# A change to a kernel

A Trainium2 kernel in raw Bass. Each change is traced through the code before it is run; then its result is given, and at the end why.

## The reference

~~~python
import numpy as np
import jax
import jax.numpy as jnp
def _softmax(x, axis=-1):
    return jax.nn.softmax(x, axis=axis)
def _gelu(x):
    return jax.nn.gelu(x, approximate=True)
def _silu(x):
    return jax.nn.silu(x)
def _sigmoid(x):
    return jax.nn.sigmoid(x)
def _layernorm(x, axis=-1, eps=1e-05):
    m = jnp.mean(x, axis=axis, keepdims=True)
    v = jnp.var(x, axis=axis, keepdims=True)
    return (x - m) / jnp.sqrt(v + eps)
def _scatter_add(tgt, idx, src, axis=0):
    return tgt.at[idx].add(src)
def _segment_sum(src, seg, n):
    return jax.ops.segment_sum(src, seg, n)
kernel_name = 'mk_adj_resnorm_d1_adj_r2_75c012'
def setup_inputs(seed: int=0):
    np.random.seed(seed)
    _w = jnp.asarray
    def _rec_inputs():
        import jax
        import jax.numpy as jnp
        _gk = jax.random.key(seed)
        x = 0.0002279 + 0.9999 * jax.random.normal(jax.random.fold_in(_gk, 1), (8192, 128), jnp.float32)
        _a = jax.random.bernoulli(jax.random.fold_in(_gk, 2), 0.000488281, (8192, 8192))
        adj = _a.astype(jnp.int32)
        return (x, adj)
    x, adj = _rec_inputs()
    def _L0_gnn_setup():
        import jax, jax.numpy as jnp
        import numpy as np
        N = 4096
        IN_F = 128
        OUT_F = 128
        ALPHA = 0.2
        NEG_FILL = -9000000000000000.0
        key = jax.random.key(seed)
        k_adj, k_h, k_w, k_a = jax.random.split(key, 4)
        adj = jax.random.randint(k_adj, (N, N), 0, 2, dtype=jnp.int32)
        h = jax.random.normal(k_h, (N, IN_F), dtype=jnp.float32)
        W = jax.random.normal(k_w, (IN_F, OUT_F), dtype=jnp.float32) * (2.0 / (IN_F + OUT_F)) ** 0.5
        a = jax.random.normal(k_a, (2 * OUT_F, 1), dtype=jnp.float32) * (2.0 / (2 * OUT_F + 1)) ** 0.5
        return {'adj': adj, 'h': h, 'W': W, 'a': a}
    _L0_gnn_all = _L0_gnn_setup()
    _L0_gnn_in = {k: v for k, v in _L0_gnn_all.items() if k in ('W', 'a')}
    del _L0_gnn_all
    return {'x': x, 'adj': adj, 'L0_gnn_W': _L0_gnn_in['W'], 'L0_gnn_a': _L0_gnn_in['a']}
def reference(x, adj, L0_gnn_W, L0_gnn_a):
    import jax
    import jax.numpy as jnp
    def _L0_gnn_ref(adj, h, W, a):
        import jax, jax.numpy as jnp
        import numpy as np
        N = 4096
        IN_F = 128
        OUT_F = 128
        ALPHA = 0.2
        NEG_FILL = -9000000000000000.0
        Wh = h @ W
        Wh1 = Wh @ a[:OUT_F, :]
        Wh2 = Wh @ a[OUT_F:, :]
        e = jax.nn.leaky_relu(Wh1 + Wh2.T, ALPHA)
        attention = jnp.where(adj > 0, e, jnp.float32(NEG_FILL))
        attention = jax.nn.softmax(attention, axis=1)
        h_prime = attention @ Wh
        return jax.nn.elu(h_prime)
    x = _layernorm(x + _L0_gnn_ref(adj, x, L0_gnn_W, L0_gnn_a), axis=-1)
    return x
_drawn_inputs = setup_inputs
def setup_inputs(seed=0):
    import zlib
    import numpy as np
    out = dict(_drawn_inputs(seed))
    spreads = {}
    factors = {}
    for name, (base, spread) in spreads.items():
        noise = np.random.default_rng([zlib.crc32(name.encode()), seed]).standard_normal(out[name].shape)
        drawn = base * np.exp(spread * noise) if base else spread * noise
        out[name] = jnp.asarray(drawn.astype(out[name].dtype))
    for name, factor in factors.items():
        out[name] = (out[name] * factor).astype(out[name].dtype)
    return out
~~~

## The kernel

This version passes the check below. Parts that the changes do not touch are left out, as marked.

~~~python
import math
from contextlib import ExitStack
import concourse.bass as bass
from concourse import mybir
ALU = mybir.AluOpType
ACT = mybir.ActivationFunctionType
AX = mybir.AxisListType
F32 = mybir.dt.float32
BF16 = mybir.dt.bfloat16
I32 = mybir.dt.int32
U32 = mybir.dt.uint32
RMAX = bass.bass_isa.ReduceOp.max
P = 128
ALPHA = 0.2
EPS = 1e-05
def gat_norm(nc, adj_t, x_t, x, w, w_t, a_t, out):
    N, F = x.shape
    NT = N // P
    CH = 4
    CJ = NT // CH
    TG = 4
    NG = NT // TG
    DC = 2
    DJ = NT // DC
    DS = CH // DC
    RA = 4
    RM = 4
    WB = 16
    WJ = P // WB
    WN = NT * WJ
    KW = 16
    ND = 5
    NA = KW - ND
    NX = 8
    NS = NA + NX
    FV = F + 1
    FX = F + 2
    XD = 8
    SPREAD = 80.0
    FAR = 1e30
    TINY = 1e-37
    UNIT = float(WN)
    SIGN = float(WN << (WB - 1))
    FLOOR = -2.0 * SIGN
    STEP = N // WB
    BACK = float(STEP * (WB - 1) + STEP * (127 + WN.bit_length() - 1))
    NONE = 2.0 * N
    batches = [list(range(TG * g, TG * g + TG)) for g in range(NG - 1)]
    batches += [[NT - 4, NT - 3], [NT - 2], [NT - 1]]
    NB = len(batches)
    group = [b[0] // TG for b in batches]
    local = [slice(b[0] % TG, b[0] % TG + len(b)) for b in batches]
    size = [len(b) for b in batches]
    latest = [b[-1] for b in batches]
    mine = [sum(size[k] for k in range(n % 4, n + 1, 4)) for n in range(NB)]
    parts = [[t for t in (b[:2], b[2:]) if t] for b in batches]
    part_at = [sum(len(p) for p in parts[:n]) for n in range(NB)]
    with ExitStack() as ctx:
        def sb(name, shape, dt=F32):
            return ctx.enter_context(nc.sbuf_tensor(name, shape, dt))
        def sem(name):
            return ctx.enter_context(nc.semaphore(name))
        adj_ring = sb("adj_ring", [P, RA, DJ, P], I32)
        mask_ring = sb("mask_ring", [P, RM, CJ, P], BF16)
        vals = sb("vals", [P, NT, FX])
        stage = sb("stage", [P, N])
# ... lines 67 to 74 left out
        eps_sb = sb("eps_sb", [P, 1])
# ... lines 76 to 146 left out
        expd = sb("expd", [P, TG, F])
        res = sb("res", [P, TG, F])
        stats = sb("stats", [P, TG, 6])
        mdif = sb("mdif", [P, TG, 1])
        msum = sb("msum", [P, TG, 1])
        vsum = sb("vsum", [P, TG, 1])
        mean = sb("mean", [P, TG, 1])
        sdev = sb("sdev", [P, TG, 1])
        rstd = sb("rstd", [P, TG, 1])
        y_out = sb("y_out", [P, 2, TG, F])
        psum = ctx.enter_context(nc.psum_tensor("psum", [P, 8, 512], F32))
        table = nc.dram_tensor("table", [N + 1, FX], F32, kind="Internal").ap()
        table_rows = table[0:N].rearrange("(p t) f -> p t f", t=NT)
        GB = 2 * TG * (ND + 1) * FX
        found = stage[:, 0:GB].rearrange("p (b t s f) -> p b t s f", b=2, t=TG, s=ND + 1)
        s_small = sem("s_small")
        s_xt = [sem(f"s_xt{r}") for r in range(XD)]
        s_adj = [sem(f"s_adj{r}") for r in range(RA)]
        s_const = sem("s_const")
# ... lines 166 to 211 left out
        s_w = sem("s_w")
        s_mac = sem("s_mac")
        s_acc = sem("s_acc")
        s_head = sem("s_head")
        s_neg = sem("s_neg")
        s_exp = sem("s_exp")
        s_full = sem("s_full")
        s_stat = sem("s_stat")
        s_var = sem("s_var")
        s_sd = sem("s_sd")
        s_rstd = sem("s_rstd")
        s_xin = [sem(f"s_xin{k}") for k in range(2)]
        s_xused = sem("s_xused")
        s_y = sem("s_y")
        s_out = [sem(f"s_out{k}") for k in range(2)]
        s_fin = sem("s_fin")
        s_ft = sem("s_ft")
        s_flag = sem("s_flag")
        c_epi = sem("c_epi")
        c_neg = sem("c_neg")
# ... lines 232 to 266 left out
        XC = N // XD
        WF = 3
        fills = [(j, min(WF, NT - j)) for j in range(0, NT, WF)]
        def wh_bank(k):
            return 4 + k % 4
        def out_stores(n):
            return sum(1 for k in range(n) if group[k] % 2 == group[n] % 2 and group[k] < group[n])
        def list_bank(n):
            return 1 if n == NB - 1 else (4, 7)[n % 2]
        def sum_at(n, lt):
            if n == NB - 1:
                return psum[:, 0, 0:FV]
            return psum[:, 5 + lt // 2, (lt % 2) * FV:(lt % 2 + 1) * FV]
        block = ctx.enter_context(nc.Block())
        @block.sync
        def _(sp):
            sp.dma_start(w_tr[:, :], w_t).then_inc(s_small, 16)
            sp.dma_start(a_sb[:, :], a_t).then_inc(s_small, 16)
            sp.dma_start(w_ext[:, 0:F], w).then_inc(s_small, 16)
            for r in range(XD):
                sp.dma_start(stage[:, r * XC:(r + 1) * XC], x_t[:, r * XC:(r + 1) * XC]).then_inc(s_xt[r], 16)
            def rows(g):
                if g >= 2:
                    sp.wait_ge(s_xused, g - 1)
                sp.dma_start(x_in[:, g % 2], x_rows[:, TG * g:TG * g + TG, :]).then_inc(s_xin[g % 2], 16)
            for m in range(NT * DC):
                slot = m % RA
                if m >= RA:
                    sp.wait_ge(s_mask, DS * (m - RA + 1))
                sp.dma_start(adj_ring[:, slot].rearrange("p q i -> p (q i)"), adj_t[m]).then_inc(s_adj[slot], 16)
                if m % (TG * DC) == 3 * DC - 1 and m >= TG * DC:
                    rows(m // (TG * DC) - 1)
            rows(NG - 1)
            sp.wait_ge(s_flag, 1)
            with sp.If(sp.value_load(wide[0:1, 0:1]) > 0):
                sp.wait_ge(s_y, NB)
                sp.wait_ge(s_fin, 1)
                sp.dma_start(c_xtile, x_t[:, 0:P]).then_inc(c_xt, 16)
                with sp.Fori(1, NT) as jt:
                    sp.wait_ge(c_wh, jt)
                    sp.dma_start(c_xtile, x_t[:, bass.ds(jt * P, P)]).then_inc(c_xt, 16)
                sp.wait_ge(c_whsb, NT)
                with sp.Fori(0, NT) as g:
                    sp.dma_start(c_xcols, x_t[:, bass.ds(g * P, P)]).then_inc(c_xg, 16)
                    sp.dma_start(x_in[:, 0, 0, :], x_rows[:, bass.ds(g, 1), :].rearrange("p o f -> p (o f)")
                                 ).then_inc(c_xin, 16)
                    for sweep in range(2):
                        with sp.Fori(0, DC) as c:
                            sp.dma_start(adj_ring[:, 0].rearrange("p q i -> p (q i)"),
                                         adj_t[bass.ds(g * DC + c, 1)].rearrange("o p n -> (o p) n")
                                         ).then_inc(c_adj, 16)
                            sp.wait_ge(c_seen, (g * 2 + sweep) * DC + c + 1)
                            sp.sem_inc(c_passed, 1)
                    sp.wait_ge(c_y, g + 1)
                    sp.dma_start(out_rows[:, bass.ds(g, 1), :].rearrange("p o f -> p (o f)"), y_out[:, 0, 0, :]
                                 ).then_inc(c_out, 16)
                    sp.wait_ge(c_out, g * 16 + 16)
                    sp.sem_inc(c_passed, 1)
        @block.gpsimd
        def _(pool):
# ... lines 327 to 337 left out
            nc.gpsimd.iota(code[:, :, 0:1].rearrange("p t o -> p (t o)"), pattern=[[0, NT]], base=1,
                           channel_multiplier=1, allow_small_or_imprecise_dtypes=True).then_inc(s_pool, 1)
            pool.wait_ge(s_pool, 4)
            nc.gpsimd.affine_select(out=ident[:, :], in_=ident[:, :], compare_op=ALU.not_equal, fill=1.0, base=0,
                                    pattern=[[-1, P]], channel_multiplier=1).then_inc(s_pool, 1)
            nc.gpsimd.affine_select(out=upper[:, :], in_=upper[:, :], compare_op=ALU.is_gt, fill=0.0, base=0,
                                    pattern=[[1, P]], channel_multiplier=-1).then_inc(s_pool, 1)
            pool.wait_ge(s_wh, len(fills))
            pool.wait_ge(s_xsum, XD)
            nc.gpsimd.memset(stage[:, 0:GB], 0.0).then_inc(s_clean, 1)
            for k in range(4):
                pool.wait_ge(s_vals, 4 * (k + 1))
                pool.dma_start(table_rows[:, 16 * k:16 * k + 16, :], vals[:, 16 * k:16 * k + 16, :]
                               ).then_inc(s_table, 16)
            pool.wait_ge(s_whm, 2)
            pool.wait_ge(s_const, 4)
            pool.dma_start(table[N:N + 1], mean_row[:, :]).then_inc(s_table, 16)
            pool.wait_ge(s_table, 16 * 5)
            pool.wait_ge(s_clean, 1)
            for n in range(NB):
                k = group[n] % 2
                pool.wait_ge(s_idx, 2 * n + 2)
                if group[n] >= 2:
                    pool.wait_ge(s_acc, group[n] - 1)
                for t in range(local[n].start, local[n].stop):
                    for s in range(ND):
                        nc.gpsimd.indirect_dma_start(
                            out=found[:, k, t, s, :], out_offset=None, in_=table,
                            in_offset=bass.IndirectOffsetOnAxis(ap=nbr_i[:, k, t, s:s + 1], axis=0),
                            bounds_check=N, oob_is_err=False).then_inc(s_near[n % 4], 16)
                pool.wait_ge(s_idx_o, n + 1)
                for t in range(local[n].start, local[n].stop):
                    nc.gpsimd.indirect_dma_start(
                        out=found[:, k, t, ND, :], out_offset=None, in_=table,
                        in_offset=bass.IndirectOffsetOnAxis(ap=over_i[:, k, t:t + 1], axis=0),
                        bounds_check=N, oob_is_err=False).then_inc(s_far[n % 4], 16)
            pool.wait_ge(s_flag, 1)
            with pool.If(pool.value_load(wide[0:1, 0:1]) > 0):
                with pool.Fori(0, NT) as g:
                    pool.wait_ge(c_mx, g + 1)
                    pool.sem_inc(c_passed, 1)
                    nc.gpsimd.partition_all_reduce(c_rowmax, c_high, P, RMAX).then_inc(c_row, 1)
        @block.scalar
        def _(act):
            def sign(n):
                m = n // DS
                act.wait_ge(s_adj[m % RA], m // RA * 16 + 16)
                if n >= RM:
                    act.wait_ge(s_pack, n - RM + 1)
                nc.scalar.activation(mask_ring[:, n % RM].rearrange("p q i -> p (q i)"),
                                     adj_ring[:, m % RA, n % DS * CJ:(n % DS + 1) * CJ].rearrange("p q i -> p (q i)"),
                                     ACT.Sign, bias=half[:, :]).then_inc(s_mask, 1)
            def exp_h(n):
                act.wait_ge(s_neg, n + 1)
                nc.scalar.activation(expd[:, local[n], :], neg[:, local[n], :], ACT.Exp).then_inc(s_exp, 1)
            def sqrt_var(n):
                act.wait_ge(s_var, n + 1)
                nc.scalar.activation(sdev[:, local[n], :], vsum[:, local[n], :], ACT.Sqrt, bias=eps_sb[:, :]
                                     ).then_inc(s_sd, 1)
            def store(n):
                act.wait_ge(s_y, n + 1)
                act.dma_start(out_rows[:, batches[n][0]:batches[n][-1] + 1, :], y_out[:, group[n] % 2, local[n], :]
                              ).then_inc(s_out[group[n] % 2], 16)
            act.wait_ge(s_const, 1)
            for n in range(6):
                sign(n)
            act.wait_ge(s_clip, 1)
            nc.scalar.activation(gam[:, :], clip[:, :], ACT.Exp, scale=-(1 - ALPHA)).then_inc(s_gam, 1)
            nc.scalar.activation(vals[:, :, F + 1], vals[:, :, F], ACT.Exp, bias=tmax[:, 1:2],
                                 scale=1 - ALPHA).then_inc(s_beta, 1)
            act.wait_ge(s_beta, 1)
            nc.scalar.activation(vals[:, :, F], vals[:, :, F], ACT.Exp, bias=tmax[:, 2:3],
                                 scale=ALPHA).then_inc(s_beta, 1)
            for it in range(NT):
                for n in range(it * CH, it * CH + CH):
                    if n >= 6:
                        sign(n)
                for b in range(NB):
                    if latest[b] + 10 == it:
                        store(b)
                    if latest[b] + 9 == it:
                        sqrt_var(b)
                    if latest[b] + 8 == it:
                        exp_h(b)
            n = NB - 1
            sqrt_var(n - 4)
            store(n - 4)
            exp_h(n - 3)
            sqrt_var(n - 3)
            exp_h(n - 2)
            exp_h(n - 1)
            store(n - 3)
            sqrt_var(n - 2)
            exp_h(n)
            sqrt_var(n - 1)
            store(n - 2)
            sqrt_var(n)
            store(n - 1)
            store(n)
            for k in range(2):
                act.wait_ge(s_out[k], 16 * sum(1 for n in range(NB) if group[n] % 2 == k))
            act.sem_inc(s_fin, 1)
            act.wait_ge(s_flag, 1)
            with act.If(act.value_load(wide[0:1, 0:1]) > 0):
                with act.Fori(0, NT) as g:
                    with act.Fori(0, NT) as jt:
                        act.wait_ge(c_d, g * NT + jt + 1)
                        nc.scalar.activation(c_prob, c_diff, ACT.Exp).then_inc(c_p, 1)
                    act.wait_ge(c_neg, g + 1)
                    nc.scalar.activation(expd[:, 0:1, :], neg[:, 0:1, :], ACT.Exp).then_inc(c_exp, 1)
                    act.wait_ge(c_var, g + 1)
                    nc.scalar.activation(sdev[:, 0:1, :], vsum[:, 0:1, :], ACT.Sqrt, bias=eps_sb[:, :],
                                         scale=1.0 / F).then_inc(c_sd, 1)
        @block.vector
        def _(dve):
            nc.vector.memset(half[:, :], -0.5).then_inc(s_const, 1)
            nc.vector.memset(eps_sb[:, :], EPS).then_inc(s_const, 1)
            nc.vector.memset(ones[:, :], 1.0).then_inc(s_const, 1)
            nc.vector.memset(mean_row[:, F:FX], 1.0).then_inc(s_const, 1)
# ... lines 457 to 460 left out
            nc.vector.tensor_scalar(pack_sum[:, :], pack_id[:, :], float(WJ * (WB - 1)), UNIT / 2, ALU.is_equal,
                                    ALU.mult).then_inc(s_pk, 1)
            for k in range(1, WB):
                nc.vector.tensor_scalar(pack_tmp[:, :], pack_id[:, :], float(WJ * (WB - 1 - k)), UNIT / 2 * 2.0 ** k,
                                        ALU.is_equal, ALU.mult).then_inc(s_pk, 1)
                dve.wait_ge(s_pk, 2 * k + 1)
                nc.vector.tensor_tensor(pack_sum[:, :], pack_sum[:, :], pack_tmp[:, :], ALU.add).then_inc(s_pk, 1)
# ... lines 468 to 473 left out
            for k, (j, nj) in enumerate(fills):
# ... lines 475 to 477 left out
                if k % 2 == 1 and k // 2 < XD:
                    r = k // 2
                    dve.wait_ge(s_xt[r], 16)
                    nc.vector.tensor_reduce(xsums[:, r:r + 1], stage[:, r * XC:(r + 1) * XC], AX.X,
                                            ALU.add).then_inc(s_xsum, 1)
            dve.wait_ge(s_whsb, len(fills))
            nc.vector.tensor_reduce(tmax_p[:, :], vals[:, :, F], AX.X, ALU.max).then_inc(s_tp, 1)
            dve.wait_ge(s_xsum, XD)
            nc.vector.tensor_reduce(xsum[:, :], xsums[:, :], AX.X, ALU.add).then_inc(s_xsum, 1)
            dve.wait_ge(s_xsum, XD + 1)
            nc.vector.tensor_scalar(xmean[:, :], xsum[:, 0:1].to_broadcast([P, P]), 1.0 / N, None,
                                    ALU.mult).then_inc(s_xsum, 1)
            dve.wait_ge(s_tpt, 1)
            nc.vector.tensor_reduce(tmax_1[:, :], psum[0:1, 6, 0:P], AX.X, ALU.max).then_inc(s_t1, 1)
            dve.wait_ge(s_tb, 1)
            nc.vector.tensor_scalar(tmax[:, 1:2], psum[:, 7, 0:1], -(1 - ALPHA), None, ALU.mult).then_inc(s_tmax, 1)
            nc.vector.tensor_scalar(tmax[:, 2:3], psum[:, 7, 0:1], -ALPHA, None, ALU.mult).then_inc(s_tmax, 1)
            nc.vector.tensor_copy(tmax[:, 0:1], psum[:, 7, 0:1]).then_inc(s_tmax, 1)
            dve.wait_ge(s_tmax, 3)
# ... lines 497 to 520 left out
            def words(it):
                t = it % TG
                rows = psum[:, it % 4, :]
                dve.wait_ge(s_pack, it * CH + CH)
                nc.vector.max(out=word[:, t, 0:8], in_=rows).then_inc(s_top, 1)
                dve.wait_ge(s_top, it * 2 + 1)
                nc.vector.match_replace(out=left[:, :], in_to_replace=word[:, t, 0:8], in_values=rows,
                                        imm_value=FLOOR).then_inc(s_seen, 1)
                dve.wait_ge(s_seen, it + 1)
                nc.vector.max(out=word[:, t, 8:16], in_=left[:, :]).then_inc(s_top, 1)
            DEC = 23
# ... lines 532 to 534 left out
                def level(k):
                    bits = rest[k][:, ts, :].bitcast(I32)
                    nc.vector.tensor_scalar(expo[k][:, ts, :], bits, 23, None,
                                            ALU.logical_shift_right).then_inc(s_dec, 1)
                    nc.vector.tensor_scalar(lead[k][:, ts, :], bits, 0x7F800000, None,
                                            ALU.bitwise_and).then_inc(s_dec, 1)
                def strip(k):
                    nc.vector.tensor_tensor(rest[k + 1][:, ts, :], rest[k][:, ts, :],
                                            lead[k][:, ts, :].bitcast(F32), ALU.subtract).then_inc(s_dec, 1)
                def second(k):
                    nc.vector.scalar_tensor_tensor(out=more[:, ts, k - 1, :], in0=expo[k][:, ts, :],
                                                   scalar=float(STEP), in1=base[:, ts, :], op0=ALU.mult,
                                                   op1=ALU.subtract).then_inc(s_dec, 1)
# ... lines 548 to 618 left out
            def positions(n):
                T, ts = size[n], local[n]
                dve.wait_ge(s_pos, n + 1)
                nc.vector.tensor_scalar(pos[:, ts], psum[:, list_bank(n), ts], float(NA - 1), None,
                                        ALU.add).then_inc(s_posb, 1)
                dve.wait_ge(s_count, n + 1)
                dve.wait_ge(s_posb, 3 * n + 1)
                nc.vector.scalar_tensor_tensor(out=pos_x[:, ts], in0=pos[:, ts], scalar=float(NX - NA),
                                               in1=count[:, ts], op0=ALU.add, op1=ALU.add).then_inc(s_posb, 1)
                for t in range(ts.start, ts.stop):
                    nc.vector.tensor_scalar(onehot[:, t, :], iota_pos[:, :], pos[:, t:t + 1], None, ALU.is_equal)
                dve.wait_ge(s_posb, 3 * n + 2)
                for t in range(ts.start, ts.stop):
                    op = nc.vector.tensor_scalar(onehot_x[:, t, :], iota_pos[:, 0:P + NX - 1], pos_x[:, t:t + 1], None,
                                                 ALU.is_equal)
                op.then_inc(s_onehot, 1)
                nc.vector.tensor_tensor(pos_end[:, ts], pos[:, ts], extra[:, ts], ALU.add).then_inc(s_posb, 1)
                dve.wait_ge(s_posb, 3 * n + 3)
                if n:
                    dve.wait_ge(s_full, n)
                nc.vector.tensor_tensor(f_over[:, 0:T], f_over[:, 0:T], pos_end[:, ts], ALU.max).then_inc(s_full, 1)
            def listed(n):
                ts, g2 = local[n], group[n] % 2
                dve.wait_ge(s_over, n + 1)
                nc.vector.tensor_copy(over[:, g2, ts, :], psum[:, list_bank(n), 8:8 + TG * 6].rearrange(
                    "p (t k) -> p t k", k=6)[:, ts, :]).then_inc(s_oe, 1)
                dve.wait_ge(s_oe, 3 * n + 1)
                nc.vector.scalar_tensor_tensor(out=over_i[:, g2, ts], in0=over[:, g2, ts, 0], scalar=NONE,
                                               in1=over[:, g2, ts, 1], op0=ALU.add, op1=ALU.add).then_inc(s_idx_o, 1)
                nc.vector.tensor_tensor(over_g[:, ts], over[:, g2, ts, 3], over[:, g2, ts, 4],
                                        ALU.add).then_inc(s_oe, 1)
                dve.wait_ge(s_oe, 3 * n + 2)
                nc.vector.tensor_tensor(over_gam[:, g2, ts], over_g[:, ts], over[:, g2, ts, 5],
                                        ALU.add).then_inc(s_oe, 1)
            def spreads(n):
                T, ts, g2 = size[n], local[n], group[n] % 2
                tiles = slice(batches[n][0], batches[n][-1] + 1)
                dve.wait_ge(s_near[n % 4], 16 * ND * mine[n])
                nc.vector.tensor_tensor(wgt_all[:, ts, :], found[:, g2, ts, 0:ND, FV],
                                        gam[:, tiles].unsqueeze(2).to_broadcast([P, T, ND]),
                                        ALU.max).then_inc(s_wall, 1)
                dve.wait_ge(s_far[n % 4], 16 * mine[n])
                dve.wait_ge(s_oe, 3 * n + 3)
                nc.vector.tensor_tensor(over_w[:, ts], over_gam[:, g2, ts], found[:, g2, ts, ND, FV],
                                        ALU.max).then_inc(s_ow, 1)
                dve.wait_ge(s_wall, n + 1)
                nc.vector.tensor_tensor(wgt[:, ts, :], wgt_all[:, ts, :], near[:, g2, ts, :],
                                        ALU.mult).then_inc(s_w, 1)
                dve.wait_ge(s_ow, n + 1)
                for t in range(ts.start, ts.stop):
                    op = nc.vector.tensor_scalar(spread[:, t, :], iota_row[:, :], over[:, g2, t, 2:3],
                                                 over_w[:, t:t + 1], ALU.is_equal, ALU.mult)
                op.then_inc(s_spread, 1)
            def summed(n, p):
                g2, m0 = group[n] % 2, (part_at[n] + p) * ND
                if p == 0:
                    dve.wait_ge(s_w, n + 1)
                    dve.wait_ge(s_prod, n + 1)
                for s in range(ND):
                    for it in parts[n][p]:
                        t = it % TG
                        so_far = acc[:, t, :] if s else sum_at(n, t)
                        op = nc.vector.scalar_tensor_tensor(out=acc[:, t, :], in0=found[:, g2, t, s, 0:FV],
                                                            scalar=wgt[:, t, s:s + 1], in1=so_far, op0=ALU.mult,
                                                            op1=ALU.add)
                    op.then_inc(s_mac, 1)
                    dve.wait_ge(s_mac, m0 + s + 1)
                if p == len(parts[n]) - 1:
                    dve.sem_inc(s_acc, 1)
            def head(n):
                ts, k, g = local[n], size[n], group[n]
                nc.vector.tensor_scalar(den[:, ts, :], acc[:, ts, F:FV], TINY, None, ALU.max).then_inc(s_head, 1)
                dve.wait_ge(s_head, 3 * n + 1)
                nc.vector.reciprocal(rden[:, ts, :], den[:, ts, :]).then_inc(s_head, 1)
                dve.wait_ge(s_head, 3 * n + 2)
                nc.vector.tensor_tensor(agg[:, ts, :], acc[:, ts, 0:F], rden[:, ts, :].to_broadcast([P, k, F]),
                                        ALU.mult).then_inc(s_head, 1)
                dve.wait_ge(s_head, 3 * n + 3)
                nc.vector.tensor_scalar(neg[:, ts, :], agg[:, ts, :], 0.0, None, ALU.min).then_inc(s_neg, 1)
                dve.wait_ge(s_xin[g % 2], 16 * (g // 2 + 1))
                nc.vector.scalar_tensor_tensor(out=agg[:, ts, :], in0=agg[:, ts, :], scalar=0.0,
                                               in1=x_in[:, g % 2, ts, :], op0=ALU.max, op1=ALU.add
                                               ).then_inc(s_xused, 1)
            def spans(n):
                ts, t0 = local[n], 7 * n
                dve.wait_ge(s_xused, n + 1)
                dve.wait_ge(s_exp, n + 1)
                if group[n]:
                    dve.wait_ge(s_y, group[n])
                nc.vector.scalar_tensor_tensor(out=res[:, ts, :], in0=expd[:, ts, :], scalar=-1.0, in1=agg[:, ts, :],
                                               op0=ALU.add, op1=ALU.add).then_inc(s_stat, 1)
                dve.wait_ge(s_stat, t0 + 1)
                for t in range(ts.start, ts.stop):
                    op = nc.vector.bn_stats(stats[:, t, :], res[:, t, :])
                op.then_inc(s_stat, 1)
                dve.wait_ge(s_stat, t0 + 2)
                nc.vector.tensor_tensor(mdif[:, ts, :], stats[:, ts, 1:2], stats[:, ts, 4:5],
                                        ALU.subtract).then_inc(s_stat, 1)
                nc.vector.tensor_tensor(msum[:, ts, :], stats[:, ts, 1:2], stats[:, ts, 4:5],
                                        ALU.add).then_inc(s_stat, 1)
                nc.vector.tensor_tensor(vsum[:, ts, :], stats[:, ts, 2:3], stats[:, ts, 5:6],
                                        ALU.add).then_inc(s_stat, 1)
                dve.wait_ge(s_stat, t0 + 3)
                nc.vector.scalar_tensor_tensor(out=mdif[:, ts, :], in0=mdif[:, ts, :], scalar=0.25,
                                               in1=mdif[:, ts, :], op0=ALU.mult, op1=ALU.mult).then_inc(s_stat, 1)
                dve.wait_ge(s_stat, t0 + 4)
                nc.vector.tensor_scalar(mean[:, ts, :], msum[:, ts, :], 0.5, None, ALU.mult).then_inc(s_stat, 1)
                dve.wait_ge(s_stat, t0 + 6)
                nc.vector.scalar_tensor_tensor(out=vsum[:, ts, :], in0=vsum[:, ts, :], scalar=1.0 / F,
                                               in1=mdif[:, ts, :], op0=ALU.mult, op1=ALU.add).then_inc(s_var, 1)
            def normed(n):
                ts = local[n]
                dve.wait_ge(s_sd, n + 1)
                nc.vector.reciprocal(rstd[:, ts, :], sdev[:, ts, :]).then_inc(s_rstd, 1)
                dve.wait_ge(s_rstd, n + 1)
                dve.wait_ge(s_stat, 7 * n + 7)
                if out_stores(n):
                    dve.wait_ge(s_out[group[n] % 2], 16 * out_stores(n))
                for t in range(ts.start, ts.stop):
                    op = nc.vector.tensor_scalar(y_out[:, group[n] % 2, t, :], res[:, t, :], mean[:, t, 0:1],
                                                 rstd[:, t, 0:1], ALU.subtract, ALU.mult)
                op.then_inc(s_y, 1)
            def flags():
                dve.wait_ge(s_flags, 4 + 3 * NB)
                dve.wait_ge(s_full, NB)
                dve.wait_ge(s_low, 1)
                for k, tile in enumerate((low, f_rest, f_wide, f_more, f_over)):
                    nc.vector.tensor_reduce(f_all[:, k:k + 1], tile[:, :], AX.X, ALU.max).then_inc(s_low, 1)
                dve.wait_ge(s_low, 6)
                for k, top in enumerate((0.5, UNIT, UNIT - SIGN, 0.5 - N, float(P + NA - 0.5))):
                    nc.vector.tensor_scalar(f_is[:, k:k + 1], f_all[:, k:k + 1], top, None,
                                            ALU.is_ge).then_inc(s_low, 1)
                dve.wait_ge(s_low, 11)
                nc.vector.tensor_reduce(f_one[:, :], f_is[:, :], AX.X, ALU.max).then_inc(s_low, 1)
            for it in range(NT):
                words(it)
                for b in range(NB):
                    if it == NT - 1 and latest[b] == it:
                        decode(b)
                for b in range(NB):
                    if latest[b] + 9 == it:
                        normed(b)
                    if latest[b] + 8 == it:
                        spans(b)
                    if latest[b] + 7 == it:
                        summed(b, 1)
                        head(b)
                    if latest[b] + 6 == it:
                        summed(b, 0)
                    if latest[b] + 5 == it:
                        spreads(b)
                    if latest[b] + 2 == it:
                        listed(b)
                    if latest[b] + 1 == it:
                        positions(b)
                    if latest[b] == it and it < NT - 1:
                        decode(b)
            n = NB - 1
            positions(n)
            listed(n - 1)
            spreads(n - 3)
            listed(n)
            normed(n - 4)
            summed(n - 3, 0)
            summed(n - 3, 1)
            head(n - 3)
            flags()
            spreads(n - 2)
            summed(n - 2, 0)
            spans(n - 3)
            head(n - 2)
            spreads(n - 1)
            summed(n - 1, 0)
            head(n - 1)
            normed(n - 3)
            spans(n - 2)
            spreads(n)
            summed(n, 0)
            head(n)
            spans(n - 1)
            normed(n - 2)
            dve.wait_ge(s_ft, 1)
            nc.vector.tensor_reduce(wide[:, :], psum[0:1, 2, 0:P], AX.X, ALU.max).then_inc(s_flag, 1)
            spans(n)
            normed(n - 1)
            normed(n)
            dve.wait_ge(s_flag, 1)
            with dve.If(dve.value_load(wide[0:1, 0:1]) > 0):
                with dve.Fori(0, NT) as jt:
                    dve.wait_ge(c_wh, jt + 1)
                    nc.vector.tensor_copy(vals[:, bass.ds(jt, 1), :].rearrange("p o f -> p (o f)"),
                                          psum[:, 0, 0:FX]).then_inc(c_whsb, 1)
                dve.wait_ge(c_whsb, NT)
                nc.vector.tensor_copy(t_col[:, :], vals[:, :, F]).then_inc(c_set, 1)
                dve.wait_ge(c_set, 1)
                nc.vector.memset(vals[:, :, F:FV], 1.0).then_inc(c_set, 1)
                with dve.Fori(0, NT) as g:
# ... lines 816 to 821 left out
                    with dve.Fori(0, DC) as c:
                        dve.wait_ge(c_adj, ((g * 2) * DC + c) * 16 + 16)
                        for q in range(DJ):
                            k0 = ((g * DC + c) * DJ + q) * 3
                            nc.vector.tensor_scalar(c_edge, adj_ring[:, 0, q, :], 0.0, 2 * FAR, ALU.is_gt,
                                                    ALU.mult).then_inc(c_max, 1)
                            dve.wait_ge(c_max, k0 + 1)
                            nc.vector.tensor_scalar(c_tedge, c_edge, -FAR, t_col[:, bass.ds(c * DJ + q, 1)], ALU.add,
# ... lines 830 to 843 left out
                    nc.vector.scalar_tensor_tensor(out=c_sub, in0=c_z, scalar=ALPHA, in1=c_z, op0=ALU.mult,
                                                   op1=ALU.max).then_inc(c_m, 1)
                    dve.wait_ge(c_m, g * 2 + 2)
                    dve.sem_inc(c_passed, 1)
                    with dve.Fori(0, DC) as c:
                        dve.wait_ge(c_adj, ((g * 2 + 1) * DC + c) * 16 + 16)
                        for q in range(DJ):
# ... lines 851 to 854 left out
                            nc.vector.scalar_tensor_tensor(out=c_leaky, in0=c_z, scalar=ALPHA, in1=c_z, op0=ALU.mult,
                                                           op1=ALU.max).then_inc(c_e, 1)
                            dve.wait_ge(c_e, k * 3 + 2)
                            nc.vector.tensor_tensor(c_tedge, c_leaky, c_sub, ALU.subtract).then_inc(c_e, 1)
                            dve.wait_ge(c_e, k * 3 + 3)
                            nc.vector.tensor_scalar(c_diff, c_tedge, 0.0, None, ALU.min).then_inc(c_d, 1)
                            dve.wait_ge(c_p, k + 1)
                            nc.vector.scalar_tensor_tensor(out=c_wgt, in0=adj_ring[:, 0, q, :], scalar=0.0, in1=c_prob,
# ... lines 863 to 915 left out
        def _(pe):
# ... lines 917 to 927 left out
            def packed(it, c):
                n = it * CH + c
                if c == 0:
                    if it >= 4:
                        pe.wait_ge(s_seen, it - 3)
                    nc.tensor.matmul(psum[:, it % 4, :], one_row[:, :], bias_rhs[:, :, :].rearrange("o j w -> o (j w)"),
                                     start=True, stop=False, skip_group_check=True)
                pe.wait_ge(s_mask, n + 1)
                for q in range(CJ):
                    at = (c * CJ + q) * WJ
                    op = nc.tensor.matmul(psum[:, it % 4, at:at + WJ], mask_ring[:, n % RM, q, :], pack[:, :],
                                          start=False, stop=True, skip_group_check=True)
                op.then_inc(s_pack, 1)
            def offsets(n):
                pe.wait_ge(s_extra, n + 1)
                nc.tensor.matmul(psum[:, list_bank(n), local[n]], upper[:, :], extra[:, local[n]], start=True,
                                 stop=True).then_inc(s_pos, 1)
            def compact(n):
                pe.wait_ge(s_onehot, n + 1)
                pe.wait_ge(s_entry, n + 1)
                for t in range(local[n].start, local[n].stop):
                    rows = psum[:, list_bank(n), 8 + t * 6:14 + t * 6]
                    for s in range(NA):
                        nc.tensor.matmul(rows, onehot[:, t, NA - 1 - s:NA - 1 - s + P], entry[:, t, s, :],
                                         start=(s == 0), stop=False)
                    for s in range(NX):
                        op = nc.tensor.matmul(rows, onehot_x[:, t, NX - 1 - s:NX - 1 - s + P], entry[:, t, NA + s, :],
                                              start=False, stop=(s == NX - 1))
                op.then_inc(s_over, 1)
            def product(n):
                pe.wait_ge(s_spread, n + 1)
                for t in range(local[n].start, local[n].stop):
                    op = nc.tensor.matmul(sum_at(n, t), spread[:, t, :], found[:, group[n] % 2, t, ND, 0:FV],
                                          start=True, stop=True)
                op.then_inc(s_prod, 1)
# ... lines 963 to 968 left out
            pe.wait_ge(s_xsum, XD + 2)
            nc.tensor.matmul(psum[:, 5, 0:F], xmean[:, :], w_ext[:, 0:F], start=True, stop=True).then_inc(s_mean, 1)
            pe.wait_ge(s_const, 3)
            pe.wait_ge(s_t1, 1)
            nc.tensor.matmul(psum[:, 7, 0:1], ones[:, :], tmax_1[:, :], start=True, stop=True).then_inc(s_tb, 1)
            for it in range(NT):
                for c in range(CH):
                    if it > 0:
                        packed(it, c)
                    for b in range(NB):
                        if (it, c) == (latest[b] + 1, 1):
                            offsets(b)
                        if (it, c) == (latest[b] + 2, 2):
                            compact(b)
                        if (it, c) == (latest[b] + 6, 1):
                            product(b)
            n = NB - 1
            offsets(n)
            compact(n - 1)
            compact(n)
            product(n - 3)
            pe.wait_ge(s_low, 12)
            nc.tensor.transpose(psum[0:1, 2, 0:P], f_one[:, :], ident[:, :]).then_inc(s_ft, 1)
            product(n - 2)
            product(n - 1)
            product(n)
            pe.wait_ge(s_flag, 1)
            with pe.If(pe.value_load(wide[0:1, 0:1]) > 0):
                def wh_tile():
                    nc.tensor.matmul(psum[:, 0, 0:FX], c_xtile, w_ext[:, :], start=True, stop=True).then_inc(c_wh, 1)
                pe.wait_ge(c_xt, 16)
                wh_tile()
                with pe.Fori(1, NT) as jt:
                    pe.wait_ge(c_xt, jt * 16 + 16)
# ... lines 1003 to 1012 left out
def kernel(x, adj, L0_gnn_W, L0_gnn_a):
# ... lines 1014 to 1030 left out
    args = [nc.dram_tensor(k, v.shape, mybir.dt.from_np(v.dtype), kind="ExternalInput").ap()
            for k, v in arrays.items()]
    out = nc.dram_tensor("out", x.shape, F32, kind="ExternalOutput").ap()
# ... lines 1034 to 1037 left out
~~~

## The check

Each version is built for the chip and then run in the instruction-level simulator with its race detector on. The run must end, and the outputs must be finite and agree with the reference within bounds. A version can fail by a data race, a semaphore race, a deadlock, NaN or inf, wrong values, a read of memory that it has not written, or a refusal by the build. The simulator fills memory that was never written with NaN and refuses most reads of bytes that still belong to an earlier tile.

## Change 1, to the kernel above

~~~diff
--- before.py
+++ after.py
@@ -45,8 +45,8 @@
     STEP = N // WB
     BACK = float(STEP * (WB - 1) + STEP * (127 + WN.bit_length() - 1))
     NONE = 2.0 * N
-    batches = [list(range(TG * g, TG * g + TG)) for g in range(NG - 1)]
-    batches += [[NT - 4, NT - 3], [NT - 2], [NT - 1]]
+    batches = [list(range(TG * g, TG * g + TG)) for g in range(NG - 3)]
+    batches += [[t, t + 1] for t in range(NT - 12, NT - 2, 2)] + [[NT - 2], [NT - 1]]
     NB = len(batches)
     group = [b[0] // TG for b in batches]
     local = [slice(b[0] % TG, b[0] % TG + len(b)) for b in batches]
@@ -54,6 +54,9 @@
     latest = [b[-1] for b in batches]
     mine = [sum(size[k] for k in range(n % 4, n + 1, 4)) for n in range(NB)]
     parts = [[t for t in (b[:2], b[2:]) if t] for b in batches]
+    until = [sum(1 for b in batches if b[0] // TG <= g) for g in range(NG)]
+    after_spr = [4 if len(b) == TG else 3 for b in batches]
+    after_mac = [6 if len(b) == TG else 4 for b in batches]
     part_at = [sum(len(p) for p in parts[:n]) for n in range(NB)]
     with ExitStack() as ctx:
         def sb(name, shape, dt=F32):
@@ -153,6 +156,12 @@
         mean = sb("mean", [P, TG, 1])
         sdev = sb("sdev", [P, TG, 1])
         rstd = sb("rstd", [P, TG, 1])
+        var = sb("var", [P, TG, 1])
+        var_h = sb("var_h", [P, TG, 1])
+        root_i = sb("root_i", [P, TG, 1], I32)
+        root_t = sb("root_t", [P, TG, 1])
+        root_u = sb("root_u", [P, TG, 1])
+        root = [sb(f"root{k}", [P, TG, 1]) for k in range(3)]
         y_out = sb("y_out", [P, 2, TG, F])
         psum = ctx.enter_context(nc.psum_tensor("psum", [P, 8, 512], F32))
         table = nc.dram_tensor("table", [N + 1, FX], F32, kind="Internal").ap()
@@ -218,8 +227,7 @@
         s_full = sem("s_full")
         s_stat = sem("s_stat")
         s_var = sem("s_var")
-        s_sd = sem("s_sd")
-        s_rstd = sem("s_rstd")
+        s_root = sem("s_root")
         s_xin = [sem(f"s_xin{k}") for k in range(2)]
         s_xused = sem("s_xused")
         s_y = sem("s_y")
@@ -287,7 +295,7 @@
                 sp.dma_start(stage[:, r * XC:(r + 1) * XC], x_t[:, r * XC:(r + 1) * XC]).then_inc(s_xt[r], 16)
             def rows(g):
                 if g >= 2:
-                    sp.wait_ge(s_xused, g - 1)
+                    sp.wait_ge(s_xused, until[g - 2])
                 sp.dma_start(x_in[:, g % 2], x_rows[:, TG * g:TG * g + TG, :]).then_inc(s_xin[g % 2], 16)
             for m in range(NT * DC):
                 slot = m % RA
@@ -358,7 +366,7 @@
                 k = group[n] % 2
                 pool.wait_ge(s_idx, 2 * n + 2)
                 if group[n] >= 2:
-                    pool.wait_ge(s_acc, group[n] - 1)
+                    pool.wait_ge(s_acc, max(until[group[n] - 2], n - 3))
                 for t in range(local[n].start, local[n].stop):
                     for s in range(ND):
                         nc.gpsimd.indirect_dma_start(
@@ -390,10 +398,6 @@
             def exp_h(n):
                 act.wait_ge(s_neg, n + 1)
                 nc.scalar.activation(expd[:, local[n], :], neg[:, local[n], :], ACT.Exp).then_inc(s_exp, 1)
-            def sqrt_var(n):
-                act.wait_ge(s_var, n + 1)
-                nc.scalar.activation(sdev[:, local[n], :], vsum[:, local[n], :], ACT.Sqrt, bias=eps_sb[:, :]
-                                     ).then_inc(s_sd, 1)
             def store(n):
                 act.wait_ge(s_y, n + 1)
                 act.dma_start(out_rows[:, batches[n][0]:batches[n][-1] + 1, :], y_out[:, group[n] % 2, local[n], :]
@@ -409,29 +413,23 @@
             nc.scalar.activation(vals[:, :, F], vals[:, :, F], ACT.Exp, bias=tmax[:, 2:3],
                                  scale=ALPHA).then_inc(s_beta, 1)
             for it in range(NT):
-                for n in range(it * CH, it * CH + CH):
+                for c in range(CH):
+                    n = it * CH + c
                     if n >= 6:
                         sign(n)
-                for b in range(NB):
-                    if latest[b] + 10 == it:
-                        store(b)
-                    if latest[b] + 9 == it:
-                        sqrt_var(b)
-                    if latest[b] + 8 == it:
-                        exp_h(b)
+                    for b in range(NB - 4):
+                        if (it, c) == (latest[b] + after_mac[b] + 1, 2):
+                            exp_h(b)
+                        if (it, c) == (latest[b] + after_mac[b] + 3, 2):
+                            store(b)
             n = NB - 1
-            sqrt_var(n - 4)
+            exp_h(n - 3)
             store(n - 4)
-            exp_h(n - 3)
-            sqrt_var(n - 3)
             exp_h(n - 2)
+            store(n - 3)
             exp_h(n - 1)
-            store(n - 3)
-            sqrt_var(n - 2)
+            store(n - 2)
             exp_h(n)
-            sqrt_var(n - 1)
-            store(n - 2)
-            sqrt_var(n)
             store(n - 1)
             store(n)
             for k in range(2):
@@ -694,6 +692,8 @@
                 nc.vector.tensor_tensor(agg[:, ts, :], acc[:, ts, 0:F], rden[:, ts, :].to_broadcast([P, k, F]),
                                         ALU.mult).then_inc(s_head, 1)
                 dve.wait_ge(s_head, 3 * n + 3)
+                if g:
+                    dve.wait_ge(s_exp, until[g - 1])
                 nc.vector.tensor_scalar(neg[:, ts, :], agg[:, ts, :], 0.0, None, ALU.min).then_inc(s_neg, 1)
                 dve.wait_ge(s_xin[g % 2], 16 * (g // 2 + 1))
                 nc.vector.scalar_tensor_tensor(out=agg[:, ts, :], in0=agg[:, ts, :], scalar=0.0,
@@ -704,7 +704,7 @@
                 dve.wait_ge(s_xused, n + 1)
                 dve.wait_ge(s_exp, n + 1)
                 if group[n]:
-                    dve.wait_ge(s_y, group[n])
+                    dve.wait_ge(s_y, until[group[n] - 1])
                 nc.vector.scalar_tensor_tensor(out=res[:, ts, :], in0=expd[:, ts, :], scalar=-1.0, in1=agg[:, ts, :],
                                                op0=ALU.add, op1=ALU.add).then_inc(s_stat, 1)
                 dve.wait_ge(s_stat, t0 + 1)
@@ -726,11 +726,31 @@
                 dve.wait_ge(s_stat, t0 + 6)
                 nc.vector.scalar_tensor_tensor(out=vsum[:, ts, :], in0=vsum[:, ts, :], scalar=1.0 / F,
                                                in1=mdif[:, ts, :], op0=ALU.mult, op1=ALU.add).then_inc(s_var, 1)
+                rsqrt(n)
+            def rsqrt(n):
+                ts, r0 = local[n], 13 * n
+                dve.wait_ge(s_var, n + 1)
+                nc.vector.tensor_scalar(var[:, ts, :], vsum[:, ts, :], EPS, None, ALU.add).then_inc(s_root, 1)
+                dve.wait_ge(s_root, r0 + 1)
+                nc.vector.tensor_scalar(root_i[:, ts, :], var[:, ts, :].bitcast(I32), 1, None,
+                                        ALU.logical_shift_right).then_inc(s_root, 1)
+                nc.vector.tensor_scalar(var_h[:, ts, :], var[:, ts, :], -0.5, None, ALU.mult).then_inc(s_root, 1)
+                dve.wait_ge(s_root, r0 + 2)
+                nc.vector.tensor_scalar(root[0][:, ts, :].bitcast(I32), root_i[:, ts, :], -1.0, float(0x5F3759DF),
+                                        ALU.mult, ALU.add).then_inc(s_root, 1)
+                for k in range(3):
+                    y, y2 = root[k], rstd if k == 2 else root[k + 1]
+                    dve.wait_ge(s_root, r0 + 4 + 3 * k)
+                    nc.vector.tensor_tensor(root_t[:, ts, :], y[:, ts, :], y[:, ts, :], ALU.mult).then_inc(s_root, 1)
+                    dve.wait_ge(s_root, r0 + 5 + 3 * k)
+                    nc.vector.tensor_tensor(root_u[:, ts, :], root_t[:, ts, :], var_h[:, ts, :],
+                                            ALU.mult).then_inc(s_root, 1)
+                    dve.wait_ge(s_root, r0 + 6 + 3 * k)
+                    nc.vector.scalar_tensor_tensor(out=y2[:, ts, :], in0=root_u[:, ts, :], scalar=1.5,
+                                                   in1=y[:, ts, :], op0=ALU.add, op1=ALU.mult).then_inc(s_root, 1)
             def normed(n):
                 ts = local[n]
-                dve.wait_ge(s_sd, n + 1)
-                nc.vector.reciprocal(rstd[:, ts, :], sdev[:, ts, :]).then_inc(s_rstd, 1)
-                dve.wait_ge(s_rstd, n + 1)
+                dve.wait_ge(s_root, 13 * n + 13)
                 dve.wait_ge(s_stat, 7 * n + 7)
                 if out_stores(n):
                     dve.wait_ge(s_out[group[n] % 2], 16 * out_stores(n))
@@ -750,57 +770,57 @@
                                             ALU.is_ge).then_inc(s_low, 1)
                 dve.wait_ge(s_low, 11)
                 nc.vector.tensor_reduce(f_one[:, :], f_is[:, :], AX.X, ALU.max).then_inc(s_low, 1)
-            for it in range(NT):
+            n = NB - 1
+            for it in range(NT - 1):
                 words(it)
                 for b in range(NB):
-                    if it == NT - 1 and latest[b] == it:
-                        decode(b)
-                for b in range(NB):
-                    if latest[b] + 9 == it:
+                    mac = latest[b] + after_mac[b]
+                    if mac + 2 == it:
                         normed(b)
-                    if latest[b] + 8 == it:
+                    if mac + 1 == it:
                         spans(b)
-                    if latest[b] + 7 == it:
-                        summed(b, 1)
+                    if mac == it:
+                        summed(b, len(parts[b]) - 1)
                         head(b)
-                    if latest[b] + 6 == it:
+                    if mac - 1 == it and len(parts[b]) == 2:
                         summed(b, 0)
-                    if latest[b] + 5 == it:
+                    if latest[b] + after_spr[b] == it:
                         spreads(b)
                     if latest[b] + 2 == it:
                         listed(b)
                     if latest[b] + 1 == it:
                         positions(b)
-                    if latest[b] == it and it < NT - 1:
+                    if latest[b] == it:
                         decode(b)
-            n = NB - 1
+            listed(n - 2)
+            positions(n - 1)
+            summed(n - 3, 0)
+            head(n - 3)
+            words(NT - 1)
+            decode(n)
+            listed(n - 1)
             positions(n)
-            listed(n - 1)
-            spreads(n - 3)
+            normed(n - 4)
             listed(n)
-            normed(n - 4)
-            summed(n - 3, 0)
-            summed(n - 3, 1)
-            head(n - 3)
-            flags()
             spreads(n - 2)
+            spans(n - 3)
             summed(n - 2, 0)
-            spans(n - 3)
             head(n - 2)
+            normed(n - 3)
             spreads(n - 1)
+            spans(n - 2)
             summed(n - 1, 0)
             head(n - 1)
-            normed(n - 3)
-            spans(n - 2)
+            normed(n - 2)
+            flags()
+            spans(n - 1)
+            normed(n - 1)
             spreads(n)
             summed(n, 0)
             head(n)
-            spans(n - 1)
-            normed(n - 2)
             dve.wait_ge(s_ft, 1)
             nc.vector.tensor_reduce(wide[:, :], psum[0:1, 2, 0:P], AX.X, ALU.max).then_inc(s_flag, 1)
             spans(n)
-            normed(n - 1)
             normed(n)
             dve.wait_ge(s_flag, 1)
             with dve.If(dve.value_load(wide[0:1, 0:1]) > 0):
@@ -975,22 +995,20 @@
                 for c in range(CH):
                     if it > 0:
                         packed(it, c)
-                    for b in range(NB):
+                    for b in range(NB - 1):
                         if (it, c) == (latest[b] + 1, 1):
                             offsets(b)
-                        if (it, c) == (latest[b] + 2, 2):
+                        if (it, c) == ((latest[b] + 2, 2) if size[b] == TG else (latest[b] + 1, 3)):
                             compact(b)
-                        if (it, c) == (latest[b] + 6, 1):
+                        if (it, c) == (latest[b] + after_spr[b] + 1, 1):
                             product(b)
             n = NB - 1
             offsets(n)
-            compact(n - 1)
             compact(n)
-            product(n - 3)
+            product(n - 2)
+            product(n - 1)
             pe.wait_ge(s_low, 12)
             nc.tensor.transpose(psum[0:1, 2, 0:P], f_one[:, :], ident[:, :]).then_inc(s_ft, 1)
-            product(n - 2)
-            product(n - 1)
             product(n)
             pe.wait_ge(s_flag, 1)
             with pe.If(pe.value_load(wide[0:1, 0:1]) > 0):
~~~

### Trace

1. The hunks, in order.
 - `batches`: the tail is recut; `NB`, `group`, `local`, `latest`, `mine` and `parts` follow.
 - New lists `until`, `after_spr`, `after_mac`.
 - New small SBUF tiles `var`, `var_h`, `root_i`, `root_t`, `root_u`, `root[0..2]`.
 - `s_sd` and `s_rstd` go; `s_root` comes.
 - `rows(g)` waits `s_xused` on `until[g - 2]`; the gathers wait `s_acc` on `max(until[group[n] - 2], n - 3)`.
 - Scalar queue: `sqrt_var` is removed, and `exp_h` and `store` are placed by `after_mac` at c == 2, with a new tail.
 - `head`: new wait on `s_exp`. `spans`: the `s_y` wait becomes `until[group[n] - 1]`, and it ends in `rsqrt(n)`.
 - `normed`: waits `s_root` in place of `s_sd`/`s_rstd`.
 - Vector main loop and tail are reordered; so are the tensor queue's `compact`, `product` and tail.

2. Numbers. N = 8192 gives NT = 64 and NG = 16. `range(NG - 3)` makes 13 full batches, n = 0..12, tiles 0..51. Then n = 13: [52,53], 14: [54,55], 15: [56,57], 16: [58,59], 17: [60,61], 18: [62], 19: [63], so NB = 20. Groups 13, 14 and 15 hold 2, 2 and 3 batches. `until[g]` = g + 1 for g ≤ 12, then 15, 17, 20. `after_mac` is 6 for n ≤ 12 and 4 afterwards; `after_spr` is 4, then 3.

3. The gathers: can two batches on one `s_near[n % 4]` be in flight together? Batch n waits `s_acc` ≥ n - 3 at least, so batch n - 4 has been summed, and `summed` follows `spreads`, which waited for that semaphore's full count. n = 17: max(15, 14) = 15; n = 19: max(15, 16) = 16. Slot reuse in `found` is covered by `until[group - 2]`: n = 13 waits 12, which ends group 11. The Trainium skill's warning that completions of two DMAs sharing a semaphore can mix is met by these waits.

4. `rsqrt` counts: 1 for `var`, 2 for `root_i` and `var_h`, 1 for `root[0]`, 9 for three rounds: 13, matching `13 * n + 13`. Waits r0+1, r0+2, r0+4 and then +3 per round put each read after its write. `rstd` is written in round k = 2, where y2 is `rstd`. `root_i` is int32, shifted right by 1, then multiplied by -1 and added to 0x5F3759DF through fp32; the skill says integers are exact only below 2^24, so the seed is slightly rounded, by about 64, which three Newton rounds absorb. Every operand is SBUF on the vector engine. No fault.

5. PSUM in the tail. `product(13)` writes bank 5 at (57, 1) after `spreads(13)` at it = 56. The loop visits b = 12 first, so `summed(12, 0)`, which reads bank 5, has completed through `s_mac` before `spreads(13)` issues. `summed(12, 1)` reads bank 6, written next by `product(14)` at (59, 1) after `spreads(14)` at it = 58. Closed by the `s_spread` wait. `list_bank` 4 and 7 alternate: `offsets(15)` needs `decode(15)` at it = 57, after `listed(13)` at it = 55.

6. The `onehot` slots: does `positions(13)` at it = 54 overwrite what `compact(12)` at (53, 2) reads? `listed(12)` at it = 53 waits `s_over` ≥ 13 before that. Closed. Lines of `decode` are left out, and its inner waits cannot be checked.

7. New wait in `head`. `head(13)`, at it = 53 + 4 = 57, waits `s_exp` ≥ `until[12]` = 13, which is `exp_h(12)`. The scalar queue places that at (51 + 7, 2) = (58, 2), after `sign(234)`, which needs `s_pack` ≥ 231, the end of packed(57, 2). The tensor queue reaches that after `product(13)`, whose `spreads(13)` ran at it = 56. `exp_h(12)` needs `s_neg` ≥ 13 from `head(12)`, which comes first in the same it = 57. So this wait is met.

8. New wait in `spans`: `dve.wait_ge(s_y, until[group[n] - 1])`. Full batches first. `spans(b)` runs at latest[b] + 7 and waits s_y ≥ b, so `normed(b - 1)` must be issued; it ran at latest[b - 1] + 8 = latest[b] + 4. For b = 1: `spans(1)` at it = 14, `normed(0)` at it = 11. For b = 12: `spans(12)` at it = 58, `normed(11)` at it = 47 + 8 = 55. Those close.

9. Now the junction of the full and the half batches. n = 12: latest 51, mac = 51 + 6 = 57, so `spans(12)` is at it = 58 and `normed(12)` at it = 59. n = 13: latest 53, mac = 53 + 4 = 57, so `spans(13)` is also at it = 58. group[13] = 13, so `spans(13)` waits s_y ≥ until[12] = 13. Is `s_y` 13 by then? It is incremented only by `op.then_inc(s_y, 1)` in `normed`, once per batch, on the vector queue. Before it = 58 `normed(0)` to `normed(11)` have run: 12 increments.

10. Can anything at it = 58 run `normed(12)` first? The loop over b takes b = 12: `if mac + 2 == it` compares 59 with 58 and is false; `if mac + 1 == it` runs `spans(12)`. Then b = 13 runs `spans(13)`, which has two earlier waits: `s_xused` ≥ 14 from `head(13)` at it = 57, and `s_exp` ≥ 14 from `exp_h(13)` at (58, 2), both met. Then it stands at s_y ≥ 13 with the value 12. The increment that would satisfy it belongs to `normed(12)`, which sits later on the same queue, in iteration 59. The skill describes the vector queue as strict FIFO, so nothing passes the blocked wait.

11. Does another engine raise `s_y`? The scalar queue only waits on it in `store`; sync waits s_y ≥ NB in the fallback. No printed line elsewhere increments it. With the vector queue stopped, `words(59)` never runs, the tensor queue stops on `s_seen`, the scalar queue stops in `store(12)` on `s_y` 13, and the sync queue stops on `s_mask`.

12. Remaining places, briefly. `rows(15)` waits `until[13]` = 15, `head(14)` at it = 59, late but attainable without the fault. Tail order on the tensor queue: `product(17)` and `product(18)` precede the transpose, matching `spreads(17)` and `spreads(18)` before `flags()`. No second cycle appears.

13. Weighing: the self-wait of step 9 depends on no timing and no data, only on the order of one queue, so it is met on every schedule. No race or illegal operand was found before it. The forecast is that the vector engine hangs at it = 58 in `spans(13)`.

Verdict before the run: it deadlocks (chance of passing: 3 in 100).

### Result

The version deadlocked.

~~~text
DeadlockException: Deadlock detected!
simulate(): machine quiescent with 18 timeline(s) still parked — deadlock:
  core 0 I-13934: parked on SemWait { wait: SyncWait { sync_type: semaphore, id: 150, ant_name: Some("s_onehot"), wait_mode: sem_ge_imm, wait_value: Some(16), wait_reg: None }, receive_overhead_ns: 12 }
  core 0 I-1557: parked on SemWait { wait: SyncWait { sync_type: semaphore, id: 153, ant_name: Some("s_idx_o"), wait_mode: sem_ge_imm, wait_value: Some(16), wait_reg: None }, receive_overhead_ns: 8 }
  core 0 I-2478: parked on SemWait { wait: SyncWait { sync_type: semaphore, id: 138, ant_name: Some("s_pack"), wait_mode: sem_ge_imm, wait_value: Some(237), wait_reg: None }, receive_overhead_ns: 8 }
  core 0 I-334: parked on SemWait { wait: SyncWait { sync_type: semaphore, id: 137, ant_name: Some("s_mask"), wait_mode: sem_ge_imm, wait_value: Some(242), wait_reg: None }, receive_overhead_ns: 0 }
  core 0 I-5822: parked on SemWait { wait: SyncWait { sync_type: semaphore, id: 179, ant_name: Some("s_y"), wait_mode: sem_ge_imm, wait_value: Some(13), wait_reg: None }, receive_overhead_ns: 7 }
[cut]
~~~

## Trying a fix

Steps 9 and 10 found this: I-5822 is `spans(13)` parked on `s_y` 13, an increment owed by `normed(12)`, later on that queue. Batch 13 needs one iteration more after its head; that also puts `head(13)`, which overwrites `agg`, behind `spans(12)`, which a moved `normed(12)` would not.

~~~diff
--- before.py
+++ after.py
@@ -58,4 +58,5 @@
     after_spr = [4 if len(b) == TG else 3 for b in batches]
     after_mac = [6 if len(b) == TG else 4 for b in batches]
+    after_mac[NG - 3] += 1
     part_at = [sum(len(p) for p in parts[:n]) for n in range(NB)]
     with ExitStack() as ctx:
~~~

`NG - 3` is index 13. Now `spans(12)` and then `head(13)` run at 58, `normed(12)` and then `spans(13)` at 59, `normed(13)` at 60. The scalar queue follows: `exp_h(13)` at (59, 2), `store(13)` at (61, 2), each after its producer's iteration. `summed` keeps batch order, so the `s_mac` counts hold. Later batches and the tail keep their places. The remaining risk is the left-out part of `decode` and the tail, which the hang hid. Chance of passing: 85 in 100.

The patched version passed the check.

The run confirms, in the simulator and not on a chip, that the patch cures the fault: `spans(13)` now follows `normed(12)`. It gives up one iteration of batch 13's earlier schedule. One phrase in the cause is false: "one iteration more after its head". The patch delays `head(13)` itself, from 57 to 58, and `spans(13)` still comes one iteration after it. No run tested the `agg` overwrite alone.

## Why change 1 failed

The deciding rule is the Trainium skill's strict FIFO vector queue: a wait that stands there ahead of its own increment cannot be met. The order of the two is the code's.

Before the change one set of delays held for every batch in the main loop, and `spans` and `normed` of the smaller batches at the end were ordered by hand after it, so `normed` of a group preceded `spans` of the next.

The printed order also holds a second fault that the hang hid and no run showed by itself. `head(13)` at it = 57 writes `agg[:, 0:2]`, which `spans(12)` still has to read at it = 58. The new `s_exp` wait in `head` guards `neg` only. A slot has to be read by its last user before the next batch overwrites it; the patch restores that order too.

A chip would hang as well (not run).

The trace in hindsight. Steps 9 and 10 decided it, and the message's `s_y` 13 confirms them. Step 11 is false twice. "the tensor queue stops on `s_seen`": the message has `s_onehot` ≥ 16, which is `compact(15)` at (58, 3). "the scalar queue stops in `store(12)` on `s_y` 13": it is parked on `s_pack` ≥ 237, the wait of `sign(240)`, which precedes `store(12)` at (60, 2). Its sync claim on `s_mask` holds. Step 6 left the inner waits of `decode` open; the pass of the patched version shows no deadlock from them in the simulator. Steps 7 and 12 passed over `head(13)` writing `agg` at it = 57, before `spans(12)` reads it.

To carry over. When batch sizes and their stage delays are recut on one in-order queue, work out, at each junction of two sizes, the iteration and loop position of every increment on that queue that a wait there needs, and check that it comes earlier. An increment from another queue must not depend on anything behind the wait. Check also that the last read of every slot comes before the next batch overwrites it.
